# A change to a kernel

A Trainium2 kernel in Tile for eight cores. Each change is traced through the code before it is run; then its result is given, and at the end why.

## The inputs

From the reference program:

~~~python
kernel_name = 'mk_sandwich_d1_jaxref_r4_343e3b'
_drawn_inputs = setup_float32
def setup_float32(seed: int=0):
    np.random.seed(seed)
    _w = jnp.asarray
    def _L0_attn_setup():
        import jax, jax.numpy as jnp
        import numpy as np
        H = 16
        G = 4
        THETA = 10000.0
        def _rope(x, cos, sin):
            x0 = x[..., ::2]
            x1 = x[..., 1::2]
            r0 = x0 * cos - x1 * sin
            r1 = x0 * sin + x1 * cos
            return jnp.stack([r0, r1], axis=-1).reshape(x.shape)
        key = jax.random.key(0)
        ks = jax.random.split(key, 5)
        B, S, D = (2, 512, 256)
        return {'x': jax.random.normal(ks[0], (B, S, D), jnp.float32), 'Wq': jax.random.normal(ks[1], (D, D), jnp.float32) * 0.02, 'Wk': jax.random.normal(ks[2], (D, D // G), jnp.float32) * 0.02, 'Wv': jax.random.normal(ks[3], (D, D // G), jnp.float32) * 0.02, 'Wo': jax.random.normal(ks[4], (D, D), jnp.float32) * 0.02}
    _L0_attn_in = _L0_attn_setup()
    def _L0_ffn_setup():
        import jax, jax.numpy as jnp
        import numpy as np
        THRESH_FACTOR = 0.7
        def ternary_quantize(w):
            delta = THRESH_FACTOR * jnp.mean(jnp.abs(w))
            return jnp.where(w > delta, 1.0, jnp.where(w < -delta, -1.0, 0.0)).astype(w.dtype)
        key = jax.random.key(0)
        k1, k2, k3 = jax.random.split(key, 3)
        B, S, D_IN, D_OUT = (8, 1024, 256, 256)
        inp = {'input': jax.random.normal(k1, (B, S, D_IN), dtype=jnp.float32), 'weight': jax.random.normal(k2, (D_OUT, D_IN), dtype=jnp.float32) * (1.0 / np.sqrt(D_IN)), 'alpha': jnp.ones((1,), dtype=jnp.float32), 'bias': jax.random.normal(k3, (D_OUT,), dtype=jnp.float32) * (1.0 / np.sqrt(D_IN))}
        return inp
    _L0_ffn_in = _L0_ffn_setup()
    _d = {'L0_attn_x': _L0_attn_in['x'], 'L0_attn_Wq': _L0_attn_in['Wq'], 'L0_attn_Wk': _L0_attn_in['Wk'], 'L0_attn_Wv': _L0_attn_in['Wv'], 'L0_attn_Wo': _L0_attn_in['Wo'], 'L0_ffn_weight': _L0_ffn_in['weight'], 'L0_ffn_alpha': _L0_ffn_in['alpha'], 'L0_ffn_bias': _L0_ffn_in['bias']}
    _x0 = _d['L0_attn_x']
    _d['L0_attn_x'] = jax.random.normal(jax.random.fold_in(jax.random.key(0), 1), (8, 1024, 256), dtype=_x0.dtype)
    del _x0
    return _d
def setup_float32(seed=0):
    import zlib
    import numpy as np
    out = dict(_drawn_inputs(seed))
    spreads = {}
    factors = {'L0_attn_Wq': 3.738, 'L0_attn_Wk': 3.697, 'L0_ffn_bias': 8.0}
    for name, (base, spread) in spreads.items():
        noise = np.random.default_rng([zlib.crc32(name.encode()), seed]).standard_normal(out[name].shape)
        drawn = base * np.exp(spread * noise) if base else spread * noise
        out[name] = jnp.asarray(drawn.astype(out[name].dtype))
    for name, factor in factors.items():
        out[name] = (out[name] * factor).astype(out[name].dtype)
    return out
def setup_inputs():
    return {k: jnp.asarray(v).astype(jnp.bfloat16) for k, v in setup_float32(0).items()}
~~~

## The kernel

This version passes the check below.

~~~python
import numpy as np
import ml_dtypes
from concourse import mybir
from concourse.libnrt import PhysicalAddress
from concourse.replica_groups import get_dma_mask_from_physical, logical_to_physical_core_id
B, S, D = 8, 1024, 256
H, G, HKV, HD = 16, 4, 4, 16
NT = 8
CHUNKS = [(0, 2), (2, 4), (4, 6), (6, 7), (7, 8)]
LAG = 1
NARM = 512
BOUND = 60.0
AF = mybir.ActivationFunctionType
ALU = mybir.AluOpType
AX = mybir.AxisListType
def input_shard_spec():
    return {"L0_attn_x": (("core_a", "core_b", "hbm"), None, None)}
def _tables():
    inv = (1.0 / np.power(np.float32(10000.0), np.arange(0, D, 2, dtype=np.float32) / np.float32(D))).astype(np.float32)
    tok = np.arange(S).reshape(128, NT).T.reshape(-1)
    ang = (tok.astype(np.float32)[:, None] * inv[None, :]).astype(np.float32).astype(np.float64)
    cos, sin = np.cos(ang), np.sin(ang)
    sign = np.where(np.arange(HD) % 2 == 0, -1.0, 1.0)
    q = np.zeros((128, HKV, S))
    for g in range(HKV):
        for hh in range(G):
            f = (g * G + hh) * (HD // 2) + np.arange(HD) // 2
            q[hh * 32:hh * 32 + 16, g] = cos[:, f].T
            q[hh * 32 + 16:hh * 32 + 32, g] = (sin[:, f] * sign[None, :]).T
    k = np.zeros((128, S))
    f = np.arange(HD) // 2
    for g in range(HKV):
        k[g * 16:g * 16 + 16] = cos[:, f].T
        k[64 + g * 16:64 + g * 16 + 16] = (sin[:, f] * sign[None, :]).T
    rep = np.zeros((128, HKV, 128))
    for g in range(HKV):
        for c in range(128):
            rep[g * 16 + c % 16, g, c] = 1.0
            rep[64 + g * 16 + c % 16, g, c] = 1.0
    bf = ml_dtypes.bfloat16
    return q.astype(bf), k.astype(bf), rep.astype(bf), np.eye(128).astype(bf)
def kernel(tc, ins, outs):
    nc = tc.nc
    bf, f32 = mybir.dt.bfloat16, mybir.dt.float32
    qtab_np, ktab_np, rep_np, id_np = _tables()
    qtab_d = nc.inline_tensor(qtab_np, name="qtab")
    ktab_d = nc.inline_tensor(ktab_np, name="ktab")
    rep_d = nc.inline_tensor(rep_np, name="rep")
    id_d = nc.inline_tensor(id_np, name="ident")
    x_d = ins["L0_attn_x"]
    out_d = outs[0]
    groups = [list(range(8))]
    ET = mybir.EngineType
    PE, DVE, ACT, POOL = ET.PE, ET.DVE, ET.Activation, ET.Pool
    import contextlib
    with contextlib.ExitStack() as es:
        cst = es.enter_context(tc.sbuf_pool(name="cst", bufs=1))
        wb = es.enter_context(tc.sbuf_pool(name="wb", bufs=2))
        wk = es.enter_context(tc.sbuf_pool(name="wk", bufs=4))
        pp = es.enter_context(tc.sbuf_pool(name="pp", bufs=12))
        sp = es.enter_context(tc.psum_pool(name="sp", bufs=2))
        avp = es.enter_context(tc.psum_pool(name="avp", bufs=1))
        mp = es.enter_context(tc.psum_pool(name="mp", bufs=1))
        x_sb = cst.tile([128, NT, D], bf, name="x_sb")
        xv = x_d[0].rearrange("(p t) d -> p t d", p=128)
        ident = cst.tile([128, 128], bf, name="ident")
        wk_raw = cst.tile([128, 2, 64], bf, name="wk_raw")
        wq_raw = cst.tile([128, 2, D], bf, name="wq_raw")
        ktab = cst.tile([128, S], bf, name="ktab_sb")
        rep = cst.tile([128, HKV, 128], bf, name="rep_sb")
        qtab = cst.tile([128, HKV, S], bf, name="qtab_sb")
        wv = cst.tile([128, 2, 64], bf, name="wv")
        wo = cst.tile([128, 2, D], bf, name="wo")
        fw = cst.tile([128, 2, D], bf, name="fw")
        bias = cst.tile([128, D], bf, name="bias")
        alpha = cst.tile([128, 1], bf, name="alpha")
        warm = cst.tile([128, 1], f32, name="warm")
        eps = cst.tile([128, 1], f32, name="eps")
        nc.vector.memset(eps[:], 1e-5)
        def wview(k):
            return ins[k][:, :].rearrange("(j p) n -> p j n", p=128)
        c0 = CHUNKS[0][1] * 128
        nc.scalar.dma_start(out=wk_raw[:], in_=wview("L0_attn_Wk"))
        nc.scalar.dma_start(out=wq_raw[:], in_=wview("L0_attn_Wq"))
        nc.scalar.activation(warm[:], eps[:], AF.Sqrt)
        nc.gpsimd.dma_start(out=ident[:], in_=id_d[:])
        nc.sync.dma_start(out=x_sb[:, 0:2], in_=xv[:, 0:2])
        nc.sync.dma_start(out=x_sb[:, 2:4], in_=xv[:, 2:4])
        nc.sync.dma_start(out=ktab[:], in_=ktab_d[:])
        nc.sync.dma_start(out=rep[:], in_=rep_d[:])
        nc.sync.dma_start(out=qtab[:, 0, 0:c0], in_=qtab_d[:, 0, 0:c0])
        nc.sync.dma_start(out=x_sb[:, 4:6], in_=xv[:, 4:6])
        nc.sync.dma_start(out=x_sb[:, 6:8], in_=xv[:, 6:8])
        nc.sync.dma_start(out=wv[:], in_=wview("L0_attn_Wv"))
        nc.sync.dma_start(out=qtab[:, 1:, 0:c0], in_=qtab_d[:, 1:, 0:c0])
        nc.sync.dma_start(out=qtab[:, :, c0:], in_=qtab_d[:, :, c0:])
        nc.sync.dma_start(out=wo[:], in_=wview("L0_attn_Wo"))
        nc.sync.dma_start(out=fw[:], in_=wview("L0_ffn_weight"))
        nc.sync.dma_start(out=bias[:], in_=ins["L0_ffn_bias"][None, :].to_broadcast([128, D]))
        nc.sync.dma_start(out=alpha[:], in_=ins["L0_ffn_alpha"][None, :].to_broadcast([128, 1]))
        nhalf = cst.tile([128, 8], f32, name="nhalf")
        nc.vector.memset(nhalf[:], -0.5)
        vext = cst.tile([128, NT, HKV, 17], bf, name="vext")
        nc.vector.memset(vext[:, :, :, 16:17], 1.0)
        onesm = cst.tile([128, 128], f32, name="onesm")
        nc.vector.memset(onesm[:], 0.7 / (D * D))
        wkk = cst.tile([128, 2, 2, 64], bf, name="wkk")
        wqq = [cst.tile([128, 2, G, 2, HD], bf, name=f"wqq{g}") for g in range(HKV)]
        def stack_k():
            nc.gpsimd.tensor_copy(wkk[:, :, 0], wk_raw[:])
            for e in range(2):
                nc.gpsimd.tensor_copy(wkk[:, :, 1].rearrange("p j (c e) -> p j c e", e=2)[:, :, :, e],
                                      wk_raw[:].rearrange("p j (c e) -> p j c e", e=2)[:, :, :, 1 - e])
        def stack_q(g):
            for j in range(2):
                wq_v = wq_raw[:, j, g * 64:(g + 1) * 64].rearrange("p (h c) -> p h c", c=HD)
                nc.gpsimd.tensor_copy(wqq[g][:, j, :, 0], wq_v)
                for e in range(2):
                    nc.gpsimd.tensor_copy(wqq[g][:, j, :, 1].rearrange("p h (c e) -> p h c e", e=2)[:, :, :, e],
                                          wq_v.rearrange("p h (c e) -> p h c e", e=2)[:, :, :, 1 - e])
        xnT = cst.tile([128, 2, S], bf, name="xnT")
        krep = cst.tile([128, HKV, S], bf, name="krep")
        qrot = cst.tile([128, HKV, S], bf, name="qrot")
        def bank(big, dt, shape):
            n = int(np.prod(shape))
            per = 512 if dt == f32 else 1024
            if big == 2:
                t = avp.tile([128, per], dt, name="av")
            elif big:
                t = sp.tile([128, 3 * per], dt, name="s_ps")
            else:
                t = mp.tile([128, per], dt, name="m_ps")
            v = t[:, 0:n]
            if len(shape) == 2:
                v = v.rearrange("p (a b) -> p a b", a=shape[0])
            if len(shape) == 3:
                v = v.rearrange("p (a b c) -> p a b c", a=shape[0], b=shape[1])
            return v
        def rstd_act(mv, n, nm):
            sd = wk.tile([128, n], f32, name=f"sd{nm}")
            nc.scalar.activation(sd[:], mv[:, :, 1], AF.Sqrt, bias=eps[:, 0:1])
            r = wk.tile([128, n], f32, name=f"r{nm}")
            nc.vector.reciprocal(r[:], sd[:])
            return r
        def rstd_pool(mv, n, nm):
            ve = wk.tile([128, n], f32, name=f"ve{nm}")
            nc.gpsimd.tensor_scalar(ve[:], mv[:, :, 1], 1e-5, 1.0, ALU.add, ALU.mult)
            r = wk.tile([128, n], f32, name=f"rp{nm}")
            nc.gpsimd.tensor_tensor(r[:], ve[:], nhalf[:, 0:n], ALU.pow)
            return r
        def stats(srcs, nm):
            n = len(srcs)
            st = wk.tile([128, n, 6], f32, name=f"st_{nm}")
            mv = wk.tile([128, n, 2], f32, name=f"mv_{nm}")
            for i, s in enumerate(srcs):
                nc.vector.bn_stats(st[:, i], s)
            for i, s in enumerate(srcs):
                nc.vector.bn_aggr(mv[:, i], st[:, i])
            return mv
        def q_proj(g, t0, t1, big=False):
            n = (t1 - t0) * 128
            cs = slice(t0 * 128, t1 * 128)
            q_ps = bank(big, f32, [n])
            for j in range(2):
                nc.tensor.matmul(q_ps, lhsT=wqq[g][:, j].rearrange("p h a c -> p (h a c)"),
                                 rhs=xnT[:, j, cs], start=j == 0, stop=j == 1)
            nc.vector.tensor_tensor(qrot[:, g, cs], q_ps, qtab[:, g, cs], ALU.mult)
        kp = cst.tile([128, S], bf, name="kp")
        def k_rep(g, t0, t1, act, big):
            cs = slice(t0 * 128, t1 * 128)
            kr_ps = bank(big, f32, [(t1 - t0) * 128])
            nc.tensor.matmul(kr_ps, lhsT=rep[:, g], rhs=kp[:, cs], start=True, stop=True)
            if act:
                nc.scalar.copy(krep[:, g, cs], kr_ps)
            else:
                nc.vector.tensor_copy(krep[:, g, cs], kr_ps)
        def v_proj(t0, n):
            v_ps = bank(0, f32, [n, 64])
            for i in range(n):
                t = t0 + i
                for j in range(2):
                    nc.tensor.matmul(v_ps[:, i], lhsT=xnT[:, j, t * 128:(t + 1) * 128], rhs=wv[:, j], start=j == 0, stop=j == 1)
            nc.vector.tensor_copy(vext[:, t0:t0 + n, :, 0:16], v_ps.rearrange("p t (g c) -> p t g c", g=HKV))
        xc = cst.tile([128, NT, D], f32, name="xc")
        mvs = {}
        fr = {}
        mv_of, r_of = {}, {}
        FB = {0: 1, 2: 2, 4: 0, 6: 2}
        def f_st(t0, tiles=(0, 1)):
            if 0 in tiles:
                fr[t0] = wk.tile([128, 2, 6], f32, name=f"st_x{t0}")
            for i in tiles:
                nc.vector.bn_stats(fr[t0][:, i], x_sb[:, t0 + i])
        def f_ag(t0):
            mv = cst.tile([128, 2, 2], f32, name=f"mv_x{t0}")
            for i in range(2):
                nc.vector.bn_aggr(mv[:, i], fr[t0][:, i])
                mvs[t0 + i] = mv[:, i, 0:1]
            fr[t0] = rstd_pool(mv, 2, f"x{t0}")
            for i in range(2):
                mv_of[t0 + i], r_of[t0 + i] = mv[:, i, 1:2], fr[t0][:, i:i + 1]
        def f_xn(t0):
            fr[t0] = [fr[t0]]
            for i in range(2):
                t = t0 + i
                xn = wk.tile([128, D], bf, name="xn")
                nc.vector.tensor_scalar(xn[:], x_sb[:, t], mvs[t], fr[t0][0][:, i:i + 1], ALU.subtract, ALU.mult)
                fr[t0].append(xn)
        def f_first():
            mv = cst.tile([128, 2, 2], f32, name="mv_x0")
            sds = []
            fr[0] = [None]
            for t in range(2):
                st = wk.tile([128, 6], f32, name=f"st_x0{t}")
                nc.vector.bn_stats(st[:], x_sb[:, t])
                nc.vector.bn_aggr(mv[:, t], st[:])
                mvs[t] = mv[:, t, 0:1]
                sd = wk.tile([128, 1], f32, name=f"sdx0{t}")
                nc.scalar.activation(sd[:], mv[:, t, 1:2], AF.Sqrt, bias=eps[:, 0:1])
                sds.append(sd)
            nc.scalar.activation(warm[:], sds[1][:], AF.Exp)
            for t in range(2):
                r = wk.tile([128, 1], f32, name=f"rx0{t}")
                nc.vector.reciprocal(r[:], sds[t][:])
                xn = wk.tile([128, D], bf, name="xn")
                nc.vector.tensor_scalar(xn[:], x_sb[:, t], mvs[t], r[:, 0:1], ALU.subtract, ALU.mult)
                fr[0].append(xn)
        def f_tr(t0):
            xT_ps = bank(FB[t0], bf, [2, 256])
            for i in range(2):
                for j in range(2):
                    nc.tensor.transpose(xT_ps[:, j, i * 128:(i + 1) * 128], fr[t0][1 + i][:, j * 128:(j + 1) * 128], ident[:])
            fr[t0] = xT_ps
        def f_copy(t0):
            nc.vector.tensor_copy(xnT[:, :, t0 * 128:(t0 + 2) * 128], fr[t0])
        def f_kmm(t0):
            cs = slice(t0 * 128, (t0 + 2) * 128)
            k_ps = bank(2 if t0 == 0 else FB[t0], f32, [256])
            for j in range(2):
                nc.tensor.matmul(k_ps, lhsT=wkk[:, j].rearrange("p a c -> p (a c)"), rhs=xnT[:, j, cs], start=j == 0, stop=j == 1)
            fr[t0] = k_ps
        def f_kmul(t0):
            cs = slice(t0 * 128, (t0 + 2) * 128)
            nc.vector.tensor_tensor(kp[:, cs], fr[t0], ktab[:, cs], ALU.mult)
        def k_rep2(t0, where, g0=0):
            cs = slice(t0 * 128, (t0 + 2) * 128)
            kr_ps = bank(where, f32, [2, 256])
            for g in range(2):
                nc.tensor.matmul(kr_ps[:, g], lhsT=rep[:, g0 + g], rhs=kp[:, cs], start=True, stop=True)
            for g in range(2):
                nc.vector.tensor_copy(krep[:, g0 + g, cs], kr_ps[:, g])
        woc = cst.tile([128, 2, D], bf, name="woc")
        wT = cst.tile([128, 2, D], bf, name="wT")
        bc = cst.tile([128, D], f32, name="bc")
        def centre(dst, src, nm):
            n = src.shape[1]
            sm = wk.tile([128, n], f32, name=f"sm{nm}")
            nc.vector.tensor_reduce(sm[:], src, axis=AX.X, op=ALU.add)
            nc.vector.tensor_scalar(sm[:], sm[:], 1.0 / D, None, ALU.mult)
            for j in range(n):
                nc.vector.tensor_scalar(dst[:, j], src[:, j], sm[:, j:j + 1], None, ALU.subtract)
        tern = []
        def ternary0():
            rs = wk.tile([128, 1], f32, name="rs")
            nc.vector.tensor_reduce(rs[:], fw[:].rearrange("p a b -> p (a b)"), axis=AX.X, op=ALU.add, apply_absolute_value=True)
            tern.append(rs)
        def ternary():
            rs = tern.pop()
            d_ps = bank(False, f32, [1])
            nc.tensor.matmul(d_ps, lhsT=onesm[:], rhs=rs[:], start=True, stop=True)
            dl = wk.tile([128, 2], f32, name="dl")
            nc.vector.tensor_copy(dl[:, 0:1], d_ps)
            nc.vector.tensor_scalar(dl[:, 1:2], d_ps, -1.0, None, ALU.mult)
            al = wk.tile([128, 1], f32, name="al")
            nc.vector.tensor_copy(al[:], alpha[:])
            ta = wb.tile([128, 2, D], bf, name="ta")
            tb = wb.tile([128, 2, D], bf, name="tb")
            nc.vector.tensor_scalar(ta[:], fw[:], dl[:, 0:1], al[:, 0:1], ALU.is_gt, ALU.mult)
            nc.vector.tensor_scalar(tb[:], fw[:], dl[:, 1:2], al[:, 0:1], ALU.is_lt, ALU.mult)
            nc.vector.tensor_tensor(ta[:], ta[:], tb[:], ALU.subtract)
            tern.append(ta)
        def ternary2():
            ta = tern[0]
            w_ps = bank(False, bf, [2, D])
            for jo in range(2):
                for ji in range(2):
                    nc.tensor.transpose(w_ps[:, ji, jo * 128:(jo + 1) * 128], ta[:, jo, ji * 128:(ji + 1) * 128], ident[:])
            wt = wb.tile([128, 2, D], bf, name="wt")
            nc.vector.tensor_copy(wt[:], w_ps)
            centre(wT, wt[:], "t")
        res = cst.tile([128, NT, D], bf, name="res")
        on = cst.tile([128, NT, D], bf, name="on")
        hsum = cst.tile([128, G], bf, name="hsum")
        nc.vector.memset(hsum[:], 0.0)
        for h in range(G):
            nc.vector.memset(hsum[32 * h:32 * h + 32, h:h + 1], 1.0)
        gm = cst.tile([128, 2, HKV], f32, name="gm")
        nc.vector.memset(gm[:], 0.0)
        flag = cst.tile([1, 1], f32, name="flag")
        flags = cst.tile([1, 8, 1], f32, name="flags")
        flag_i = cst.tile([1, 1], mybir.dt.int32, name="flag_i")
        sqq = cst.tile([128, HKV, S], bf, name="sqq")
        sqk = cst.tile([128, S], bf, name="sqk")
        def squares(dst, src):
            for g in range(HKV):
                for i in range(4):
                    cs = slice(i * 256, (i + 1) * 256)
                    nc.gpsimd.tensor_tensor(dst(g, cs), src(g, cs), src(g, cs), ALU.mult)
        def norms(sq, dst):
            n_ps = bank(0, f32, [NT * G])
            for t in range(NT):
                nc.tensor.matmul(n_ps[:, t * G:(t + 1) * G], lhsT=sq[:, t * 128:(t + 1) * 128], rhs=hsum[:], start=True, stop=True)
            nc.vector.tensor_reduce(dst, n_ps, axis=AX.X, op=ALU.max)
        def norms_q(g):
            norms(sqq[:, g], gm[:, 0, g:g + 1])
        def norms_k():
            norms(sqk[:], gm[:, 1, 0:1])
        def decide():
            mx2 = wk.tile([128, 2], f32, name="mx2")
            nc.vector.tensor_reduce(mx2[:], gm[:], axis=AX.X, op=ALU.max)
            mxb = wk.tile([128, 2], bf, name="mxb")
            nc.vector.tensor_scalar(mxb[:], mx2[:], 3.0e38, None, ALU.min)
            dec.append(mxb)
        dec = []
        def decide2():
            mxb = dec.pop()
            m_ps = bank(0, f32, [2, 128])
            for i in range(2):
                nc.tensor.matmul(m_ps[0:1, i], lhsT=mxb[:, i:i + 1], rhs=ident[:], start=True, stop=True)
            m2 = wk.tile([1, 2], f32, name="m2")
            nc.vector.tensor_reduce(m2[:], m_ps[0:1], axis=AX.X, op=ALU.max)
            pr = wk.tile([1, 1], f32, name="pr")
            nc.vector.tensor_tensor(pr[:], m2[:, 0:1], m2[:, 1:2], ALU.mult)
            nc.vector.tensor_scalar(pr[:], pr[:], (BOUND * 16.0) ** 2, None, ALU.is_le)
            nc.vector.tensor_scalar(flag[:], pr[:], -1.0, 1.0, ALU.mult, ALU.add)
            with tc.collective(replica_groups=groups, shared_outs=[flags[:]], sems=1) as cc:
                (recv,) = cc.sems
                inc = cc.remote_dma_broadcast_einops(flags[:], flag[:], remote_sem=recv, repeat="R p f -> S p R f")
                cc.wait_inc(recv, inc, acquire=[flags[:]])
        def decide3():
            nc.vector.tensor_reduce(flag_i[:], flags[:].rearrange("p r f -> p (r f)"), axis=AX.X, op=ALU.max)
        items = []
        group_of = {}
        for ci, (t0, t1) in enumerate(CHUNKS):
            kpb = 4 // (t1 - t0)
            gps = [(0, 1), (2, 3)] if ci == 0 else [(g,) for g in range(HKV)]
            for gp in gps:
                for k0 in range(0, NT, kpb):
                    for g in gp:
                        for h in range(G):
                            items.append((ci, g, h, list(range(k0, k0 + kpb))))
                for g in gp:
                    group_of[ci, g] = gp
        batches = [items[0:3], items[3:6], items[6:8]] + [items[i:i + 3] for i in range(8, len(items), 3)]
        live = {}
        def scores(b):
            its = batches[b]
            s_ps = sp.tile([128, 3, 512], f32, name="s_ps")
            for k in range(4):
                for i, (ci, g, h, ks) in enumerate(its):
                    t0, t1 = CHUNKS[ci]
                    n = (t1 - t0) * 128
                    if k < len(ks):
                        nc.tensor.matmul(s_ps[:, i, k * n:(k + 1) * n], lhsT=krep[32 * h:32 * h + 32, g, ks[k] * 128:(ks[k] + 1) * 128],
                                         rhs=qrot[32 * h:32 * h + 32, g, t0 * 128:t1 * 128], start=True, stop=True)
            live[b] = s_ps
        def expo(b):
            p_sb = pp.tile([128, 3, 512], bf, name="p_sb")
            m = len(batches[b])
            nc.scalar.activation(p_sb[:, 0:m], live[b][:, 0:m], AF.Exp, scale=1.0 / 16.0)
            live[b] = p_sb
        avs = {}
        now = [0]
        closed = [0]
        def opens(b, i):
            ci, g, h, ks = batches[b][i]
            return h == 0 and ks[0] == 0 and g == group_of[ci, g][0]
        def av(b, i):
            ci, g, h, ks = batches[b][i]
            gp = group_of[ci, g]
            t0, t1 = CHUNKS[ci]
            nq = t1 - t0
            nh = G * len(gp)
            hh = (g - gp[0]) * G + h
            n = nq * 128
            if opens(b, i):
                avs[ci, gp] = avp.tile([128, 512], f32, name="av")
            avv = avs[ci, gp][:, 0:nq * nh * 17].rearrange("p (t h c) -> p t h c", t=nq, h=nh)
            for k, kt in enumerate(ks):
                for q in range(nq):
                    first = kt == 0 and hh == 0 and q == 0
                    last = kt == NT - 1 and hh == nh - 1 and q == nq - 1
                    nc.tensor.matmul(avv[:, q, hh], lhsT=live[b][:, i, k * n + q * 128:k * n + (q + 1) * 128], rhs=vext[:, kt, g],
                                     start=first, stop=last, skip_group_check=True)
            if last:
                with tc.high_priority(offset=2000):
                    rc = wk.tile([128, nq, nh, 1], f32, name=f"rc{nq}")
                    nc.vector.reciprocal(rc[:], avv[:, :, :, 16:17])
                    nc.vector.tensor_tensor(on[:, t0:t1, gp[0] * 64:(gp[-1] + 1) * 64].rearrange("p t (h c) -> p t h c", h=nh),
                                            avv[:, :, :, 0:16], rc[:].to_broadcast([128, nq, nh, 16]), ALU.mult)
                closed[0] = now[0]
                if gp[-1] == HKV - 1:
                    chunk_done(ci)
        light, free, long = set(), {decide3}, set()
        slow = [0]
        light.add(decide3)
        def post(t, n, big, part=None):
            rstd = rstd_act if big else rstd_pool
            st = {}
            ts = range(n)
            def s1():
                onT = wb.tile([128, n, 2, 128], bf, name=f"onT{n}")
                o_ps = bank(big, bf, [n, 2, 128])
                for i in ts:
                    for j in range(2):
                        nc.tensor.transpose(o_ps[:, i, j], on[:, t + i, j * 128:(j + 1) * 128], ident[:])
                nc.vector.tensor_copy(onT[:], o_ps)
                st["onT"] = onT
            def s2(i):
                if i == 0:
                    st["y"] = bank(big, f32, [n, D])
                y_ps = st["y"]
                for j in range(2):
                    nc.tensor.matmul(y_ps[:, i], lhsT=st["onT"][:, i, j], rhs=woc[:, j], start=j == 0, stop=j == 1)
                if i < n - 1:
                    return
                mv = stats([y_ps[:, i] for i in ts], f"y{n}")
                st["r"] = rstd(mv, n, f"y{n}")
            def s2b():
                y_ps, r = st["y"], st["r"]
                st["xb"] = wb.tile([128, n, D], bf, name=f"xb{n}")
                st["x1"] = wb.tile([128, n, D], f32, name=f"x1{n}")
                if n == 1:
                    nc.vector.scalar_tensor_tensor(st["xb"][:, 0], y_ps[:, 0], r[:, 0:1], xc[:, t], ALU.mult, ALU.add)
                    nc.vector.scalar_tensor_tensor(st["x1"][:, 0], y_ps[:, 0], r[:, 0:1], x_sb[:, t], ALU.mult, ALU.add)
                    return
                xf = wb.tile([128, n, D], f32, name=f"xf{n}")
                for i in ts:
                    nc.vector.scalar_tensor_tensor(xf[:, i], y_ps[:, i], r[:, i:i + 1], xc[:, t + i], ALU.mult, ALU.add)
                    nc.gpsimd.tensor_copy(st["xb"][:, i], xf[:, i])
                for i in ts:
                    nc.gpsimd.tensor_scalar(st["x1"][:, i], xf[:, i], mvs[t + i], 1.0, ALU.add, ALU.mult)
            def s3():
                t_ps = bank(big, bf, [n, 2, 128])
                for i in ts:
                    for j in range(2):
                        nc.tensor.transpose(t_ps[:, i, j], st["xb"][:, i, j * 128:(j + 1) * 128], ident[:])
                xT = wb.tile([128, n, 2, 128], bf, name=f"xT{n}")
                nc.vector.tensor_copy(xT[:], t_ps)
                st["xT"] = xT
                mv = stats([st["xb"][:, i] for i in ts], f"w{n}")
                st["r2"] = rstd(mv, n, f"w{n}")
            def s4(i):
                if i == 0:
                    st["z"] = bank(big, f32, [n, D])
                z_ps = st["z"]
                for j in range(2):
                    nc.tensor.matmul(z_ps[:, i], lhsT=st["xT"][:, i, j], rhs=wT[:, j], start=j == 0, stop=j == 1)
                if i < n - 1:
                    return
            def s4b():
                z_ps = st["z"]
                z = wb.tile([128, n, D], f32, name=f"z{n}")
                st["zs"] = z
                for i in ts:
                    nc.vector.scalar_tensor_tensor(z[:, i], z_ps[:, i], st["r2"][:, i:i + 1], bc[:], ALU.mult, ALU.add)
                mv = stats([z[:, i] for i in ts], f"z{n}")
                st["rz"] = rstd(mv, n, f"z{n}")
            def s4c():
                z, r = st["zs"], st["rz"]
                for i in ts:
                    nc.vector.scalar_tensor_tensor(res[:, t + i], z[:, i], r[:, i:i + 1], st["x1"][:, i], ALU.mult, ALU.add)
            light.update((s2b, s4b, s4c))
            if n == 2:
                long.update((s2b, s4b))
            return [s1] + [lambda i=i: s2(i) for i in ts] + [s2b, s3] + [lambda i=i: s4(i) for i in ts] + [s4b, s4c]
        lst = {}
        w2 = cst.tile([128, 2, D], bf, name="w2")
        xw = cst.tile([128, D], f32, name="xw")
        ve7 = cst.tile([128, 1], f32, name="ve7")
        sd7 = cst.tile([128, 1], f32, name="sd7")
        wocT = cst.tile([128, 2, D], bf, name="wocT")
        def product_t():
            w_ps = bank(0, bf, [2, D])
            for j in range(2):
                for e in range(2):
                    nc.tensor.transpose(w_ps[:, e, j * 128:(j + 1) * 128], woc[:, j, e * 128:(e + 1) * 128], ident[:])
            nc.vector.tensor_copy(wocT[:], w_ps)
        def product(j):
            p_ps = bank(0, f32, [D])
            for e in range(2):
                nc.tensor.matmul(p_ps, lhsT=wocT[:, e, j * 128:(j + 1) * 128], rhs=wT[:, e], start=e == 0, stop=e == 1)
            nc.vector.tensor_copy(w2[:, j], p_ps)
        def last_x():
            t = NT - 1
            nc.gpsimd.tensor_scalar(ve7[:], mv_of[t], 1e-5, 1.0, ALU.add, ALU.mult)
            nc.gpsimd.tensor_tensor(sd7[:], ve7[:], r_of[t], ALU.mult)
            p_ps = bank(0, f32, [D])
            for j in range(2):
                nc.tensor.matmul(p_ps, lhsT=xnT[:, j, t * 128:(t + 1) * 128], rhs=wT[:, j], start=j == 0, stop=j == 1)
            nc.vector.tensor_scalar(xw[:], p_ps, sd7[:, 0:1], None, ALU.mult)
        def last_early(t):
            o_ps = bank(0, bf, [128])
            nc.tensor.transpose(o_ps, on[:, t, 0:128], ident[:])
            lst["T"] = wb.tile([128, 2, 128], bf, name="onTl")
            nc.vector.tensor_copy(lst["T"][:, 0], o_ps)
        def rstd_sq(src, nm):
            junk = wb.tile([128, D], bf, name="junk")
            ss = wk.tile([128, 1], f32, name=f"ss{nm}")
            nc.scalar.activation(junk[:], src, AF.Square, scale=D ** -0.5, accum_out=ss[:])
            sd = wk.tile([128, 1], f32, name=f"sl{nm}")
            nc.scalar.activation(sd[:], ss[:], AF.Sqrt, bias=eps[:, 0:1])
            r = wk.tile([128, 1], f32, name=f"rl{nm}")
            nc.vector.reciprocal(r[:], sd[:])
            return ss, r
        def last_y0():
            lst["y"] = [bank(1, f32, [D]), bank(0, f32, [D]), bank(1, f32, [D])]
            last_mm(0, 0)
            last_mm(1, 0)
        def last_mm(i, j):
            nc.tensor.matmul(lst["y"][i], lhsT=lst["T"][:, j], rhs=(woc, woc, w2)[i][:, j], start=j == 0, stop=j == 1)
        def last(t):
            o_ps = bank(2, bf, [128])
            nc.tensor.transpose(o_ps, on[:, t, 128:256], ident[:])
            nc.vector.tensor_copy(lst["T"][:, 1], o_ps)
            y, yv, yw = lst["y"]
            last_mm(2, 0)
            for i in range(3):
                last_mm(i, 1)
            jd = wb.tile([128, D], bf, name="jd")
            s2 = wk.tile([128, 1], f32, name="s2")
            nc.vector.scalar_tensor_tensor(jd[:], yv, 2.0 / D, xc[:, t], ALU.mult, ALU.mult, accum_out=s2[:])
            ss, r = rstd_sq(y, "y")
            a = wk.tile([128, 1], f32, name="a")
            nc.vector.tensor_scalar(a[:], ss[:], r[:, 0:1], s2[:, 0:1], ALU.mult, ALU.add)
            sd = wk.tile([128, 1], f32, name="sdw")
            nc.scalar.activation(sd[:], a[:], AF.Sqrt, scale=r[:, 0:1], bias=ve7[:, 0:1])
            u = wb.tile([128, D], f32, name="ul")
            nc.vector.scalar_tensor_tensor(u[:], yw, r[:, 0:1], xw[:], ALU.mult, ALU.add)
            r2 = wk.tile([128, 1], f32, name="rlw")
            nc.vector.reciprocal(r2[:], sd[:])
            z = wb.tile([128, D], f32, name="zl")
            nc.vector.scalar_tensor_tensor(z[:], u[:], r2[:, 0:1], bc[:], ALU.mult, ALU.add)
            x1 = wb.tile([128, D], f32, name="x1l")
            nc.vector.scalar_tensor_tensor(x1[:], yv, r[:, 0:1], x_sb[:, t], ALU.mult, ALU.add)
            _, rz = rstd_sq(z[:], "z")
            nc.vector.scalar_tensor_tensor(res[:, t], z[:], rz[:, 0:1], x1[:], ALU.mult, ALU.add)
        evs = {}
        def gather(t0, t1):
            n = (t1 - t0) * D
            if t0 not in evs:
                evs[t0] = cst.tile([128, 8, n], bf, name=f"ev{t0}")
                nc.gpsimd.memset(evs[t0][:], 0.0)
            if now[0] == 0:
                return
            ev = evs[t0]
            src = res[:, t0:t1].rearrange("p t d -> p (t d)")
            with tc.collective(replica_groups=groups, shared_outs=[ev[:]], sems=1) as cc:
                (recv,) = cc.sems
                for arm in tc.SwitchCoreId([POOL], n=NARM):
                    r = arm.logical % 8
                    cores = [logical_to_physical_core_id(arm.logical - r + i, arm.pa.node_id) for i in range(8)]
                    masks = [get_dma_mask_from_physical(c, cores[0]) for c in cores]
                    cc.remote_dma(ev[:, r], src, remote_sem=recv, pid=PhysicalAddress.from_phys(cores[0]).pnc,
                                  routing_id=arm.pa.rid, dma_engine_mask=masks[r])
                    if r == 0:
                        cc.wait_inc(recv, sum(bin(m).count("1") for m in masks), acquire=[ev[:]])
            ov = out_d.rearrange("r (p t) d -> p r t d", p=128)
            nc.sync.dma_start(out=ov[:, :, t0:t1], in_=ev[:].rearrange("p r (t d) -> p r t d", d=D))
        def send(t0, t1):
            n = (t1 - t0) * D
            if t0 not in evs:
                evs[t0] = cst.tile([128, 8, n], bf, name=f"ev{t0}")
            ev = evs[t0]
            src = res[:, t0:t1].rearrange("p t d -> p (t d)")
            with tc.collective(replica_groups=groups, shared_outs=[ev[:]], sems=1) as cc:
                (recv,) = cc.sems
                inc = cc.remote_dma_broadcast_einops(ev[:], src, remote_sem=recv, repeat="R p f -> S p R f")
                cc.wait_inc(recv, inc, acquire=[ev[:]])
            ov = out_d.rearrange("r (p t) d -> p r t d", p=128)
            nc.sync.dma_start(out=ov[:, :, t0:t1], in_=ev[:].rearrange("p r (t d) -> p r t d", d=D))
        nb = len(batches)
        start_of = {}
        for b, its in enumerate(batches):
            for ci, g, h, ks in its:
                start_of.setdefault((ci, g), b)
        bg = {}
        def at(b, fn):
            bg.setdefault(min(max(b, 0), nb - 1), []).append(fn)
        def q_piece(g, t0):
            return lambda: q_proj(g, t0, t0 + 2)
        def k_piece(t0):
            return lambda: k_rep2(t0, 0, 2)
        pieces = [q_piece(2, 0), k_piece(0), q_piece(3, 0), k_piece(2), lambda: v_proj(4, 4), k_piece(4), q_piece(0, 2), k_piece(6), q_piece(1, 2),
                  ternary0, q_piece(2, 2), ternary, q_piece(3, 2), ternary2]
        pieces += [q_piece(g, t0) for t0 in (4, 6) for g in range(HKV)]
        pieces += [norms_k, last_x, product_t, lambda: product(0), lambda: product(1)]
        pieces += [lambda g=g: norms_q(g) for g in range(HKV)] + [decide, decide2]
        at(15, lambda: centre(woc, wo[:], "o"))
        at(19, lambda: centre(bc[:, None], bias[:, None], "b"))
        due = {}
        free_at = [0]
        def chunk_done(ci):
            t0, t1 = CHUNKS[ci]
            n = t1 - t0
            if ci == len(CHUNKS) - 1:
                return
            plan = zip(*(((1, 2, 3, 4, 6, 8, 9, 10, 12), (1, 2, 3, 2, 1, 2, 3, 2, 0)) if n == 2 else ((1, 2, 3, 4, 5, 6, 8), (1, 2, 2, 1, 2, 2, 0))))
            base = max(now[0], free_at[0] - 1)
            for (off, hold), s in zip(plan, post(t0, n, False)):
                due.setdefault(base + off, []).append((s, hold))
                last_b = base + off
            fin = lambda: send(t0, t1)
            light.add(fin)
            free.add(fin)
            due.setdefault(last_b + 1, []).append((fin, 0))
        tl = CHUNKS[-1][0]
        with tc.manual_schedule(engines={PE, DVE}):
            with tc.manual_schedule(engines={ACT, POOL}):
                stack_k()
                stack_q(0)
                f_first()
                f_tr(0)
                f_st(2, (0,))
                f_copy(0)
                f_st(2, (1,))
                stack_q(1)
                f_ag(2)
                f_kmm(0)
                f_kmul(0)
                q_proj(0, 0, 2)
                k_rep(0, 0, 2, True, True)
                f_xn(2)
                q_proj(1, 0, 2, 2)
                k_rep(1, 0, 2, False, False)
                scores(0)
                expo(0)
                f_tr(2)
                f_st(4)
                scores(1)
                expo(1)
                f_copy(2)
                f_ag(4)
                f_st(6, (0,))
                f_kmm(2)
                scores(2)
                expo(2)
                f_kmul(2)
                f_xn(4)
                k_rep2(2, 2)
                f_tr(4)
                scores(3)
                expo(3)
                f_copy(4)
                f_st(6, (1,))
                f_ag(6)
                f_kmm(4)
                scores(4)
                expo(4)
                f_kmul(4)
                k_rep2(4, 0)
                scores(5)
                expo(5)
                f_xn(6)
                f_tr(6)
                scores(6)
                expo(6)
                f_copy(6)
                f_kmm(6)
                f_kmul(6)
                scores(7)
                expo(7)
                k_rep2(6, 2)
                v_proj(0, 4)
                for g in range(2, HKV):
                    stack_q(g)
            tc.no_sync_barrier()
            for t in range(NT):
                nc.gpsimd.tensor_scalar(xc[:, t], x_sb[:, t], mvs[t], 1.0, ALU.subtract, ALU.mult)
            queue = []
            done_av = 0
            for b in range(7, nb):
                now[0] = b
                if b < nb - 1:
                    scores(b + 1)
                if b > 7:
                    expo(b)
                if b == nb - 1:
                    nc.scalar.activation(warm[:], live[b][:, 0, 0:1], AF.Sqrt)
                while done_av <= b - LAG:
                    queue += [(done_av, i) for i in range(len(batches[done_av]))]
                    done_av += 1
                todo = sorted(due.pop(b, []), key=lambda e: e[0] in light)
                heavy = any(fn not in light for fn, _ in todo)
                take = all(fn in free for fn, _ in todo) and b >= free_at[0] and pieces and (b < 12 or b >= 20 or b % 4 < 3)
                npop = 0
                if b == nb - 2:
                    last_early(tl)
                while queue and b > 7:
                    qb, qi = queue[0]
                    wide = 1
                    if (opens(qb, qi) and ((qb > b - LAG - wide and 0 < qb < nb - 4) or closed[0] == b)) or npop >= (3 if take or heavy else 5):
                        break
                    queue.pop(0)
                    npop += 1
                    av(qb, qi)
                for fn, hold in todo:
                    fn()
                    if fn in long:
                        slow[0] = b
                    free_at[0] = max(free_at[0], b + hold)
                if take:
                    pieces.pop(0)()
                    if not pieces:
                        due.setdefault(b + 8, []).append((decide3, 0))
                    if len(pieces) == 11:
                        squares(lambda g, cs: sqq[:, g, cs], lambda g, cs: qrot[:, g, cs])
                if b == 20:
                    now[0] = 0
                    gather(tl, tl + 1)
                    now[0] = b
                if b == 15:
                    squares(lambda g, cs: sqk[32 * g:32 * g + 32, cs], lambda g, cs: krep[32 * g:32 * g + 32, g, cs])
                for fn in bg.get(b, []):
                    fn()
            assert not pieces
            for k in sorted(due):
                for fn, _ in due[k]:
                    fn()
            queue += [(nb - 1, i) for i in range(len(batches[nb - 1]))]
            for qb, qi in queue:
                av(qb, qi)
            last_y0()
            last(tl)
        gather(tl, tl + 1)
        rv = nc.values_load(flag_i[0:1, 0:1], min_val=0, max_val=1, skip_runtime_bounds_check_because="a comparison wrote it, 0 or 1")
        with tc.If(rv != 0):
            for t in range(NT):
                for g in range(HKV):
                    av_ps = avp.tile([128, 512], f32, name="av")
                    avv = av_ps[:, 0:G * 17].rearrange("p (h c) -> p h c", h=G)
                    for h in range(G):
                        hs = slice(32 * h, 32 * h + 32)
                        s_ps = sp.tile([128, 3, 512], f32, name="s_ps")
                        for i in range(2):
                            nc.tensor.matmul(s_ps[:, i], lhsT=qrot[hs, g, t * 128:(t + 1) * 128], rhs=krep[hs, g, i * 512:(i + 1) * 512],
                                             start=True, stop=True)
                        mx = wk.tile([128, 1], f32, name="mx")
                        nc.vector.tensor_reduce(mx[:], s_ps[:, 0:2], axis=AX.XY, op=ALU.max)
                        nmx = wk.tile([128, 1], f32, name="nmx")
                        nc.vector.tensor_scalar(nmx[:], mx[:], -1.0 / 16.0, None, ALU.mult)
                        p_sb = pp.tile([128, 3, 512], bf, name="p_sb")
                        nc.scalar.activation(p_sb[:, 0:2], s_ps[:, 0:2], AF.Exp, scale=1.0 / 16.0, bias=nmx[:, 0:1])
                        t_ps = bank(0, bf, [NT, 128])
                        pf = p_sb[:].rearrange("p a b -> p (a b)")
                        for kt in range(NT):
                            nc.tensor.transpose(t_ps[:, kt], pf[:, kt * 128:(kt + 1) * 128], ident[:])
                        pT = pp.tile([128, 3, 512], bf, name="p_sb")
                        pTf = pT[:].rearrange("p a b -> p (a b)")
                        nc.vector.tensor_copy(pTf[:, 0:NT * 128].rearrange("p (k q) -> p k q", k=NT), t_ps)
                        for kt in range(NT):
                            nc.tensor.matmul(avv[:, h], lhsT=pTf[:, kt * 128:(kt + 1) * 128], rhs=vext[:, kt, g],
                                             start=h == 0 and kt == 0, stop=h == G - 1 and kt == NT - 1, skip_group_check=True)
                    rc = wk.tile([128, 1, G, 1], f32, name="rc1")
                    nc.vector.reciprocal(rc[:, 0], avv[:, :, 16:17])
                    nc.vector.tensor_tensor(on[:, t, g * 64:(g + 1) * 64].rearrange("p (h c) -> p h c", h=G),
                                            avv[:, :, 0:16], rc[:, 0].to_broadcast([128, G, 16]), ALU.mult)
            for t in range(0, NT, 2):
                for fn in post(t, 2, False):
                    fn()
            for t0, t1 in CHUNKS:
                send(t0, t1)
~~~

## The check

Each version is built for the chip and then run in the instruction-level simulator with its race detector on. The run must end, and the outputs must be finite and agree with the reference within bounds. A version can fail by a data race, a semaphore race, a deadlock, NaN or inf, wrong values, a read of memory that it has not written, or a refusal by the build. The simulator fills memory that was never written with NaN and refuses most reads of bytes that still belong to an earlier tile. Tile gives a tile its slot at its first write; tiles of one tag take their slots in the order in which the code first writes them, while other ready work may be reordered; a deadlock over slots is found when the kernel is built.

## Change 1, to the kernel above

~~~diff
--- before.py
+++ after.py
@@ -605,7 +605,7 @@
             n = t1 - t0
             if ci == len(CHUNKS) - 1:
                 return
-            plan = zip(*(((1, 2, 3, 4, 6, 8, 9, 10, 12), (1, 2, 3, 2, 1, 2, 3, 2, 0)) if n == 2 else ((1, 2, 3, 4, 5, 6, 8), (1, 2, 2, 1, 2, 2, 0))))
+            plan = zip(*(((1, 2, 3, 4, 7, 8, 9, 10, 12), (1, 2, 3, 2, 1, 2, 3, 2, 0)) if n == 2 else ((1, 2, 3, 4, 5, 6, 8), (1, 2, 2, 1, 2, 2, 0))))
             base = max(now[0], free_at[0] - 1)
             for (off, hold), s in zip(plan, post(t0, n, False)):
                 due.setdefault(base + off, []).append((s, hold))
~~~

### Trace

1. There is one hunk. In `chunk_done`, the fifth offset of the `n == 2` plan goes from 6 to 7. `post` returns s1, s2(0), s2(1), s2b, s3, s4(0), s4(1), s4b, s4c, so the fifth is `s3`. It uses `bank(False, bf, ...)` (tag `m_ps`, one slot), `xT2`, and the tags `st_w2`, `mv_w2`, `vew2`, `rpw2`. The holds, the `n == 1` plan and `last_b` are untouched.

2. Order inside a chunk. s2b stays at base+4, s3 lands at base+7 and s4(0) at base+8. `st["xb"]` is written in s2b, `st["xT"]` in s3 before s4 reads it, and `st["r2"]` in s3 before s4b at base+10. Every name exists before its first use.

3. What fills base+6? s2(1) sets `free_at` to base+3+3 and s2b to base+4+2, both base+6. With no `todo`, `all(...)` is true and `b >= free_at` holds, so a remaining piece is taken there. s3 then sets `free_at` to base+8, and s4(0) occupies base+8. Before, the piece ran at base+7, so one piece and `s3` trade places.

4. Does that put a second tile on the single `m_ps` slot while `y_ps` is live? The last readers of `y_ps` are the `scalar_tensor_tensor` calls of s2b at base+4, already emitted. The piece allocates, fills and evacuates its tile in one call, and `t_ps` is evacuated in s3. Each slot's readers precede the next writer in PE and DVE order, so no cycle over slots forms.

5. Do piece deadlines or pop counts move? There are 256 items and nb = 86; batch b ≥ 3 holds items 3b-1 to 3b+1. Pieces 0–4 run at b=7–11, 5–7 at 12–14, 8–10 at 16–18, then 11 at b=20 through 18 at b=27. Items popped total 43 after b=20 and 64 after b=27, so chunk 0 closes at 27 with base 27.

6. Chunk 0: s1 at 28, s2 at 29 and 30, s2b at 31, piece 19 at 33, s3 at 34, s4 at 35 and 36, s4b at 37, s4c at 39, send at 40. Pops at 33 are 3 by `take` and at 34 are 3 by `heavy`; the old version had these two reasons reversed. The total is 83 then 86 either way. Piece 19 is `q_proj(1, 6, 8)`; scores of chunk 3 group 1 start with item 200 in batch 67, issued at b=66, so it is far ahead.

7. Middle trip: piece 21 runs at 41 and triggers `squares` into `sqq`. Item 127 pops at 47, base 47. Piece 28, `norms_q(1)`, moves from 54 to 53. Its `sqq` writes were emitted at 41 and are ordered by dependency. Pieces 29–32 run at 60–63, `decide2` last, so `assert not pieces` holds and `decide3` is due at 71.

8. Chunk 2, when pieces are gone: `take` becomes an empty list, hence false, so the cap could change. Item 191 pops at 65, base 65; s3 goes from 71 to 72. Popped count is 208 after b=70. At 71 only `decide3` (light) remains, the cap is 5, and 212 items are available, giving 212 where it was 211. Item 208 opens with qb=69, not above 69, so it goes. At 72, s3 is heavy: 3 pops give 215; the old path took 4 of 5, also ending at 215. The counts meet again.

9. From 73 on: 216, 219, then 224 at b=75, which closes chunk 3. `free_at` is 77 from s4(1) at 74, so base is 76, as before. Its s1 comes at 77 beside s4c; the last chunk's overlap is unaltered.

10. At 71 `decide3` now runs before s3 rather than after it in the same batch. Could DVE wait on flags that need s3 on another core? The broadcast is issued in `decide2` at 63 and carries `flag`, which depends on norms. The remote wait therefore depends on earlier work on every core.

11. Values: s3 transposes and measures the same `xb`; no operand, engine, dtype or size changes. POOL's `rstd_pool` result still reaches s4b through its tile dependency, and `m_ps` reuse across PE and DVE stays synchronised, which the Trainium skill's PSUM page demands per bank and quadrant.

12. Forecast: the riskiest new access is the piece at base+6 taking the `m_ps` slot between `y_ps` and `t_ps`; the s2b reads at base+4 close it. The version is expected to pass.

Verdict before the run: it passes the check (chance of passing: 96 in 100).

### Result

The version passed the check.

## Why change 1 passed

A near version deadlocked:

~~~text
concourse.bass_interp.DeadlockException: Deadlock detected!
Tile m_ps_2547 (needed by I-2548, InstMatmult from kernel.py::416) is waiting for a slot of tag 'm_ps' (without tag= or offset=, a tile's tag is its name) of pool 'mp' (bufs=1); all of that tag's slots are held by m_ps_2526.
If the tiles on a line above must be live at the same time, raise bufs= for their tag or give some of them another tag.
Core 0, ins I-2549, InstMatmult from kernel.py::416 deadlocked waiting for instruction I-2548, InstMatmult from kernel.py::416 to start in instruction I-2549
[cut]
~~~

From that version to this one:

~~~diff
--- before.py
+++ after.py
@@ -606,5 +606,5 @@
             if ci == len(CHUNKS) - 1:
                 return
-            plan = zip(*(((1, 2, 3, 5, 7, 9, 10, 11, 13), (1, 2, 4, 2, 1, 2, 3, 2, 0)) if n == 2 else ((1, 2, 3, 4, 5, 6, 8), (1, 2, 2, 1, 2, 2, 0))))
+            plan = zip(*(((1, 2, 3, 4, 7, 8, 9, 10, 12), (1, 2, 3, 2, 1, 2, 3, 2, 0)) if n == 2 else ((1, 2, 3, 4, 5, 6, 8), (1, 2, 2, 1, 2, 2, 0))))
             base = max(now[0], free_at[0] - 1)
             for (off, hold), s in zip(plan, post(t0, n, False)):
~~~

The easiest place to break is the single `m_ps` slot (`mp`, `bufs=1`) when chunk 3 closes while `post` of chunk 2 still holds its z tile. `s4(0)` takes that tile and `s4b` reads it last.

By hand count, chunk 2 has base 65: `s4(0)` falls at b=73, `s4(1)` at 74 and `s4b` at 75. Item 223 also pops at 75, so `chunk_done` sees `free_at` 77 and `base = max(now[0], free_at[0] - 1)` gives 76. Chunk 3's `s1` comes at 77, after `s4b`.

The near plan moves base to 66 and puts `s4(0)` at 75, `s4(1)` at 76 and `s4b` at 77. Chunk 3 again closes at 75, but `av` runs before `todo`, so the hold of `s4(0)` is not yet in `free_at`, which is 74. Base is 75, and `s1` lands at 76, between `s4(0)` and `s4b`.

Its transposes need the slot that z holds, and its DVE copy stands ahead of `s4b` in the manual order. That is the cycle. I-2548 and I-2549 share one line, which counts to the transpose in `s1`; tiles and instructions appear to share one counter, and counting it back from `m_ps_2547` over the `onT1` tile, `s4(1)`, `expo(76)` and `scores(77)` to `s4(0)` makes `m_ps_2526` z. The rule, one live tile in a one-slot tag, comes from the message.

On a chip. No chip run of this version is shown, and a pass in the simulator leaves that open.

The trace in hindsight. The forecast was right. Step 9 decides it: 224 items by b=75, `free_at` 77, base 76, `s1` at 77. It names only `s4c` beside that `s1`; the protecting fact, `s4b` already emitted at 75, goes unsaid there. Step 12 ranks the piece at base+6 as riskiest, although the near version fails at the handover between chunks 2 and 3.

The recount agrees on 43, 64, 83, 86, 208, 212, 215, 216, 219 and 224, and on closings at 27, 47, 65 and 75. 

The result settles the doubts of steps 4 and 10: neither the moved piece nor the earlier `decide3` blocks in the simulator.

To carry over. When step offsets or holds of a software pipeline over a one-slot PSUM tag change, count the batch where each chunk closes and check that the next chunk's first step comes after the last reader of the tile still held, remembering that holds of the closing batch itself are not yet counted.
